# A change to a kernel

A Trainium2 kernel in raw Bass. Each change is traced through the code before it is run; then its result is given, and at the end why.

## The inputs

From the reference program:

~~~python
kernel_name = 'mk_adaln_d1_jaxref_r4_9b2dc8'
~~~

The reference program's inputs, by name, type and shape:

~~~text
L0_attn_x: float32 [4, 512, 512]
L0_attn_ln1_g: float32 [512]
L0_attn_ln1_b: float32 [512]
L0_attn_ln2_g: float32 [512]
L0_attn_ln2_b: float32 [512]
L0_attn_tm_decay: float32 [512]
L0_attn_tm_first: float32 [512]
L0_attn_tm_mk: float32 [1, 1, 512]
L0_attn_tm_mv: float32 [1, 1, 512]
L0_attn_tm_mr: float32 [1, 1, 512]
L0_attn_Wk: float32 [512, 512]
L0_attn_Wv: float32 [512, 512]
L0_attn_Wr: float32 [512, 512]
L0_attn_Wo: float32 [512, 512]
L0_attn_cm_mk: float32 [1, 1, 512]
L0_attn_cm_mr: float32 [1, 1, 512]
L0_attn_Wkey: float32 [2048, 512]
L0_attn_Wval: float32 [512, 2048]
L0_attn_Wcr: float32 [512, 512]
L0_ffn_Wsh_up: float32 [2, 512, 256]
L0_ffn_Wsh_down: float32 [2, 256, 512]
L0_ffn_Wrt_up: float32 [16, 512, 256]
L0_ffn_Wrt_down: float32 [16, 256, 512]
L0_ffn_W_router: float32 [512, 16]
L0_c: float32 [4, 512]
L0_wmod: float32 [512, 3072]
~~~

## The kernel

This version passes the check below. Parts that the changes do not touch are left out, as marked.

~~~python
from contextlib import ExitStack
import concourse.bass as bass
from concourse import mybir
F32 = mybir.dt.float32
F32R = mybir.dt.float32r
BF16 = mybir.dt.bfloat16
I32 = mybir.dt.int32
ALU = mybir.AluOpType
ACT = mybir.ActivationFunctionType
AX = mybir.AxisListType
P = 128
H = 512
KT = H // P
NB = 4
T = 512
TT = T // P
NT = NB * TT
F = 4 * H
MF = F // P
EPS = 1e-5
UNIT = KT * H
HALF = UNIT // 2
NE = 16
NS = NB * T * 2 // P + NE
FULL = NB * T * 2 // P
NSX = NS + 4
RING = 7
# ... lines 28 to 33 stand in the diff
V_MK, V_MV, V_MR, V_CK, V_CR, V_G1, V_B1, V_G2, V_B2, V_FIRST = range(10)
class Count:
    def __init__(self, sem, step=1):
        self.sem, self.step, self.n = sem, step, 0
    def up(self, ins):
        self.n += 1
        ins.then_inc(self.sem, self.step)
        return self.n
def adaln_block(nc, x_d, c_d, wmod_d, vecs_d, wtm_d, wcm_d, wrt_d, wex_d, out_d):
    top = ExitStack()
    with top:
        def sem(name):
            return top.enter_context(nc.semaphore(name))
        def sbuf(stack, name, shape, dt=F32):
            return stack.enter_context(nc.sbuf_tensor(name, shape, dt))
        def psum(stack, name, shape, dt=F32):
            return stack.enter_context(nc.psum_tensor(name, shape, dt))
        mod_s = nc.dram_tensor("mod_s", (6, NB, H), F32).ap()
        h0_s = nc.dram_tensor("h0_s", (NT, P, H), F32).ap()
        x2_s = nc.dram_tensor("x2_s", (NT, P, H), F32).ap()
        x4_s = nc.dram_tensor("x4_s", (NT, P, H), F32).ap()
        h5_s = nc.dram_tensor("h5_s", (NT, P, H), F32).ap()
        h5T_s = nc.dram_tensor("h5T_s", (NB, P, KT, T), F32).ap()
        base_s = nc.dram_tensor("base_s", (NT, P, H), F32).ap()
        xs_s = nc.dram_tensor("xs_s", (NSX * P, H), F32).ap()
        ys_s = nc.dram_tensor("ys_s", (NSX * P, H), F32).ap()
        sr_s = nc.dram_tensor("sr_s", (NT, P, H), F32).ap()
# ... lines 61 to 67 left out
        tab = sbuf(top, "tab", [1, 1, NSX], I32)
# ... lines 69 to 75 left out
        sidx = sbuf(top, "sidx", [1, NSX])
        iot = sbuf(top, "iot", [P, NSX], I32)
# ... lines 78 to 117 left out
        ph1.close()
        ps1.close()
        ph2 = ExitStack()
        cm_w = sbuf(ph2, "cm_w", [P, 8, 2, KT, H], F32R)
        xkr = sbuf(ph2, "xkr", [P, 2, T])
        xk = sbuf(ph2, "xk", [P, 2, KT, T], F32R)
        silu = sbuf(ph2, "silu", [P, NSILU, 2, T], F32R)
        ld = sbuf(ph2, "ld", [P, 2, 2, H])
        bc2 = sbuf(ph2, "bc2", [P, 3, H])
        x4b = sbuf(ph2, "x4b", [P, TT, H])
        h5b = sbuf(ph2, "h5b", [P, 2, H])
        h5T = sbuf(ph2, "h5T", [P, 2, KT, P])
        st5 = sbuf(ph2, "st5", [P, 2, 6])
        mv5 = sbuf(ph2, "mv5", [P, 2, 2])
        rs5 = sbuf(ph2, "rs5", [P, 2])
        ps2 = ExitStack()
        kk_ps = [psum(ps2, f"kk_ps{i}", [P, 512]) for i in range(2)]
        kv_ps = [psum(ps2, f"kv_ps{i}", [P, 512]) for i in range(4)]
        t5_ps = psum(ps2, "t5_ps", [P, KT, P])
        rt_ps = psum(ps2, "rt_ps", [P, NT, NE])
        ph2.close()
        ps2.close()
        ph3 = ExitStack()
        ex_w = sbuf(ph3, "ex_w", [P, RING, 2, UNIT], F32R)
        ht = sbuf(ph3, "ht", [P, 2, KT, T], F32R)
        h5r = sbuf(ph3, "h5r", [P, 2, T])
        mid = sbuf(ph3, "mid", [P, 2, 2, KT, T], F32R)
# ... lines 145 to 151 stand in the diff
        tmp = sbuf(ph3, "tmp", [P, NT, NE])
        red = sbuf(ph3, "red", [P, NT])
        red2 = sbuf(ph3, "red2", [P, NT])
        chosen = sbuf(ph3, "chosen", [P, NT, NE], BF16)
        off = sbuf(ph3, "off", [P, NT + 1, NE])
        ntile = sbuf(ph3, "ntile", [P, NE])
        tends = sbuf(ph3, "tends", [P, NE])
        cmp = sbuf(ph3, "cmp", [1, NSX, NE])
        tabf = sbuf(ph3, "tabf", [1, 4, NSX])
        ps3 = ExitStack()
        up_ps = [psum(ps3, f"up_ps{i}", [P, 512]) for i in range(2)]
        dn_ps = [psum(ps3, f"dn_ps{i}", [P, 512]) for i in range(3)]
        pf_ps = psum(ps3, "pf_ps", [P, 2, NT, NE])
        ph3.close()
        ps3.close()
        ph4 = ExitStack()
        sbuf(ph4, "ex_w4", [P, RING, 2, UNIT], F32R)
        bsb = sbuf(ph4, "bsb", [P, NT, H])
        gb2 = sbuf(ph4, "gb2", [P, NB, H])
        xsb = sbuf(ph4, "xsb", [P, 2, H])
        xsT = sbuf(ph4, "xsT", [P, 2, 2, KT, P], F32R)
        mb = sbuf(ph4, "mb", [P, 2, H // 2])
        mbT = sbuf(ph4, "mbT", [P, 2, 2, 2, P], F32R)
        ysb = sbuf(ph4, "ysb", [P, 2, H])
        g1b = sbuf(ph4, "g1b", [P, 4, H])
        g2b = sbuf(ph4, "g2b", [P, 4, H])
        ps4 = ExitStack()
# ... lines 179 to 193 left out
        s_wlo = sem("s_wlo")
# ... lines 195 to 200 left out
        s_h0st = [sem(f"s_h0st{i}") for i in range(TT)]
# ... lines 202 to 221 left out
        s_sr = sem("s_sr")
        s_srst = [sem("s_srst0"), sem("s_srst1")]
        s_h0r = [sem("s_h0r0"), sem("s_h0r1")]
        s_x2 = sem("s_x2")
        s_x2st = [sem(f"s_x2st{i}") for i in range(TT)]
        s_st3 = sem("s_st3")
        s_rs3 = sem("s_rs3")
        s_xkst = [sem("s_xkst0"), sem("s_xkst1")]
        s_dve = sem("s_dve")
        s_con = sem("s_con")
        s_zero = sem("s_zero")
        s_h5r = [sem("s_h5r0"), sem("s_h5r1")]
        s_hthi = sem("s_hthi")
        s_htlo = sem("s_htlo")
        s_up = sem("s_up")
        s_gelu = sem("s_gelu")
        s_midhi = sem("s_midhi")
        s_midlo = sem("s_midlo")
        s_dn = sem("s_dn")
        s_gsh = sem("s_gsh")
        s_base = sem("s_base")
        s_gb = sem("s_gb")
        s_x4l = [sem("s_x4l0"), sem("s_x4l1")]
        s_basest = [sem("s_basest0"), sem("s_basest1")]
        s_sub = sem("s_sub")
        s_exp = sem("s_exp")
# ... lines 248 to 255 stand in the diff
        s_xs = [sem("s_xs0"), sem("s_xs1")]
        s_tx = sem("s_tx")
        s_txhi = sem("s_txhi")
        s_txlo = sem("s_txlo")
        s_u4 = sem("s_u4")
        s_g4 = sem("s_g4")
        s_tm = sem("s_tm")
        s_tmhi = sem("s_tmhi")
        s_tmlo = sem("s_tmlo")
        s_d4 = sem("s_d4")
        s_y4 = sem("s_y4")
# ... lines 267 to 276 stand in the diff
        s_kk = sem("s_kk")
        s_silu = sem("s_silu")
        s_sihi = sem("s_sihi")
        s_silo = sem("s_silo")
        s_kv = sem("s_kv")
        s_kvr = sem("s_kvr")
        s_ld = [sem("s_ld0"), sem("s_ld1")]
        s_lds = [sem(f"s_lds{i}") for i in range(TT)]
        s_bc2 = sem("s_bc2")
        s_x3 = sem("s_x3")
        s_gx3 = sem("s_gx3")
        s_x4 = sem("s_x4")
        s_st5 = sem("s_st5")
        s_rs5 = sem("s_rs5")
        s_hcb = sem("s_hcb")
        s_h5 = sem("s_h5")
        s_x4st = [sem("s_x4st0"), sem("s_x4st1")]
        s_h5st = [sem("s_h5st0"), sem("s_h5st1")]
        s_t5 = sem("s_t5")
        s_h5T = sem("s_h5T")
        s_h5Tst = [sem("s_h5Tst0"), sem("s_h5Tst1")]
        s_rt = sem("s_rt")
        s_id = sem("s_id")
        order1 = []
        for b in range(NB):
            order1 += [("K", b), ("V", b), ("R", b)]
# ... lines 303 to 309 left out
                turns.append((2, b - 1))
            if b + 1 < NB:
                turns.append((1, b + 1))
        turns.append((2, NB - 1))
        used_by = {"K": s_kw, "V": s_vm, "R": s_sig, "S": s_sr, "O": s_x2}
        block = top.enter_context(nc.Block())
        def mm3(pe, out, lhs, rhs, first, last):
            pe.matmul(out, lhs[0], rhs[0], start=first, stop=False)
            pe.matmul(out, lhs[0], rhs[1], start=False, stop=False)
            return pe.matmul(out, lhs[1], rhs[0], start=False, stop=last)
        w_of = {"K": wkv_w[:, 0], "V": wkv_w[:, 1], "R": wro_w[:, 0], "O": wro_w[:, 1], "S": wro_w[:, 2]}
        w_load_order = ["K", "V", "R", "O", "S"]
        raw_order = [("K", 0), ("V", 0)]
        for b in range(NB):
            raw_order.append(("R", b))
            if b:
                raw_order += [("S", b - 1), ("X", b - 1)]
            if b + 1 < NB:
                raw_order += [("K", b + 1), ("V", b + 1)]
        raw_order += [("S", NB - 1), ("X", NB - 1)]
        split_order = [r for r in raw_order if r[0] != "X"]
        def xk_stored(n):
            return 16 * sum(1 for i in range(n) if i % 2 == (n - 1) % 2 and raw_order[i // KT][0] == "X")
        def cm_half(n):
            n -= 10
            return wcm_d[n // 2, :, (n % 2) * HALF:(n % 2 + 1) * HALF]
# ... lines 336 to 341 stand in the diff
            last = (NB - 1) * MF
            return [(s_kk, last + 4), (s_kv, last + 4), (s_kk, last + 8), (s_kv, last + 8),
                    (s_kv, last + 12), (s_kk, last + 16), (s_kv, last + 16)]
        def cm_unit(u):
            return cm_w[:, UNIT_SLOT[u]]
        def cm_free():
            return [mm_count("K", NB - 1, 3), mm_count("V", NB - 1, 3), mm_count("R", NB - 1, 3),
                    mm_count("O", NB - 1, 3), mm_count("O", NB - 1, 3)] + 3 * [mm_count("S", NB - 1, 3)]
        def raw_count(s, b, k):
            return raw_order.index((s, b)) * KT + k + 1
        def split_count(s, b, k):
            return split_order.index((s, b)) * KT + k + 1
        def hn_count(kind, b, j):
            return turns.index((kind, b)) * TT + j + 1
        def hT_count(kind, b):
            return (turns.index((kind, b)) + 1) * TT
        def stage_index(s, b):
            return order1.index((s, b))
        def mm_count(s, b, j):
            return order1.index((s, b)) * 4 + j + 1
        def mix_slot(s, b):
            return split_order.index((s, b)) % 2
        def bank_free(eng, s, b, j):
            i = stage_index(s, b)
            if i == 0:
                return
# ... lines 368 to 370 left out
        def _(sp):
# ... lines 372 to 377 left out
            def load_x(b, tiles=range(TT)):
                for j in tiles:
                    t = b * TT + j
                    if b:
                        sp.wait_ge(s_h0st[j], 16 * b)
                        sp.wait_ge(s_hn, hn_count(1, b - 1, j))
                    sp.dma_start(xb[:, j], x_d[t]).then_inc(s_x[j], 16)
            def load_bc(b):
# ... lines 386 to 389 left out
                sp.dma_start(ca_bc[:, :], mod_s[1, b:b + 1, :].partition_broadcast(P)).then_inc(s_bc, 16)
                sp.dma_start(sa_bc[:, :], mod_s[0, b:b + 1, :].partition_broadcast(P)).then_inc(s_bc, 16)
            def load_half(n, src):
                if n >= 2:
                    sp.wait_ge(s_whi, n - 1)
                    sp.wait_ge(s_wlo, n - 1)
                sp.dma_start(stage[:, n % 2], src).then_inc(s_stage[n % 2], 16)
            def clear_slots(i):
                n = -(-NSX // NB)
                sp.wait_ge(s_con, 1)
                for q in range(i * n, min(NSX, (i + 1) * n)):
                    for rows_s in (xs_s, ys_s):
                        if rows_s is xs_s or q >= FULL:
                            sp.dma_start(rows_s[q * P:(q + 1) * P, :].rearrange("p (k c) -> p k c", k=KT),
                                         zero[:, :].rearrange("p (k c) -> p k c", k=1).to_broadcast([P, KT, P]))\
                                .then_inc(s_zero, 16)
# ... lines 406 to 411 left out
            for i in (0, 1):
                sp.dma_start(mod_s[i], modr[:, i]).then_inc(s_modst, 16)
# ... lines 414 to 418 left out
            def store_h0(b, tiles=range(TT)):
                for j in tiles:
                    t = b * TT + j
                    sp.wait_ge(s_h0, t + 1)
                    sp.dma_start(h0_s[t], xb[:, j]).then_inc(s_h0st[j], 16)
            def load_h0(b, tiles):
                for j in tiles:
                    t = b * TT + j
                    sp.wait_ge(s_h0st[j], 16 * (b + 1))
# ... lines 428 to 456 left out
            for i in range(2, 6):
                sp.dma_start(mod_s[i], modr[:, i]).then_inc(s_modst, 16)
# ... lines 459 to 508 left out
            def load_bc2(b):
                if b:
                    sp.wait_ge(s_h5, TT * b)
                for i, m in enumerate((2, 4, 3)):
                    sp.dma_start(bc2[:, i], mod_s[m, b:b + 1, :].partition_broadcast(P)).then_inc(s_bc2, 16)
# ... lines 514 to 527 left out
            def store_tile(t):
# ... lines 529 to 532 left out
                sp.dma_start(h5_s[t], h5b[:, t % 2]).then_inc(s_h5st[t % 2], 16)
            def store_h5T(t):
                sp.wait_ge(s_h5T, t + 1)
                j = t % TT
                sp.dma_start(h5T_s[t // TT, :, :, j * P:(j + 1) * P], h5T[:, t % 2]).then_inc(s_h5Tst[t % 2], 16)
            def load_h5r(n):
# ... lines 539 to 541 left out
                if k == 0:
                    for i in range(2):
                        sp.wait_ge(s_h5Tst[i], 32 * (b + 1))
# ... lines 545 to 563 left out
                for j in range(TT):
                    t = b * TT + j
                    store_tile(t)
                    if b == NB - 1 and j < TT - 1:
                        load_h5r(KT + 1 + j)
                    if t >= 1:
                        store_h5T(t - 1)
                if b + 1 < NB:
                    load_bc2(b + 1)
                    load_sr(b + 1)
                if b == NB - 1:
                    store_h5T(NT - 1)
            for i in range(2):
                sp.wait_ge(s_x4st[i], 16 * NT // 2)
                sp.wait_ge(s_h5st[i], 16 * NT // 2)
                sp.wait_ge(s_h5Tst[i], 16 * NT // 2)
            sp.wait_ge(s_h5, NT)
            sp.wait_ge(s_rt, NT)
            def load_gb(b):
                if b:
                    sp.wait_ge(s_gsh, b * TT)
                sp.dma_start(gb_bc[:, :], mod_s[5, b:b + 1, :].partition_broadcast(P)).then_inc(s_gb, 16)
            def load_x4(t):
                if t >= 2:
                    sp.wait_ge(s_base, t - 1)
                sp.dma_start(x4l[:, t % 2], x4_s[t]).then_inc(s_x4l[t % 2], 16)
            def store_base(t):
# ... lines 591 to 599 stand in the diff
            load_gb(0)
            load_x4(0)
            load_x4(1)
            for n in (36, 37):
                load_half(n, ex_half(n))
            for t in range(4):
                load_h5l(t)
            for t in range(NT):
# ... lines 608 to 620 stand in the diff
                    sp.wait_ge(s_basest[0], 16 * TT)
# ... lines 622 to 631 stand in the diff
                return a.rearrange("(s p) h -> s p h", p=P)[bass.ds(q, 1)].rearrange("s p h -> (s p) h")
            def load_xs(q, par, wait=None):
                if wait is not None:
                    sp.wait_ge(s_tx, wait)
                sp.dma_start(xsb[:, par], rows(xs_s, q)).then_inc(s_xs[par], 16)
            def store_y(q, par, count):
                sp.wait_ge(s_y4, count)
# ... lines 639 to 648 stand in the diff
            with sp.Fori(0, pairs) as i:
                load_xs(i * 2 + 4, 0, i * 2 + 3)
                store_y(i * 2, 0, i * 2 + 1 + AHEAD)
                load_xs(i * 2 + 5, 1, i * 2 + 4)
                store_y(i * 2 + 1, 1, i * 2 + 2 + AHEAD)
            store_y(pairs * 2, 0, pairs * 2 + 1 + AHEAD)
            sp.wait_ge(s_yst[0], pairs * 16 + 32)
            sp.sem_inc(s_end, 1)
            sp.wait_ge(s_yst[1], pairs * 16 + 16)
            sp.sem_inc(s_end, 1)
            for t in range(NT):
# ... lines 660 to 666 stand in the diff
                pe.wait_ge(s_wmod[i], 16)
                for k in range(KT):
                    mm = pe.matmul(mm_ps[i % 4][0:NB, :], cT[:, k, :], wmod[:, i, k, :],
                                   start=k == 0, stop=k == KT - 1)
                mm.then_inc(s_modps, 1)
            def turn(kind, b, tiles=range(TT)):
                for j in tiles:
                    n = hn_count(kind, b, j)
                    pe.wait_ge(s_hn, n)
                    if n > 2:
                        pe.wait_ge(s_hT, n - 2)
                    for k in range(KT):
                        mm = pe.transpose(tp_ps[(n - 1) % 2][:, k, :], hn[:, (n - 1) % 2, k * P:(k + 1) * P],
                                          ident[:, :])
                    mm.then_inc(s_tp, 1)
            def channels_out(s, b, tiles=range(KT)):
                m_ = mix[:, mix_slot(s, b)]
                if b == 0:
                    n = 2 * (w_load_order.index(s) + 1)
                    pe.wait_ge(s_whi, n)
                    pe.wait_ge(s_wlo, n)
                for m in tiles:
                    bank_free(pe, s, b, m)
                    for k in range(KT):
                        if m == 0:
                            pe.wait_ge(s_mhi, split_count(s, b, k))
                            pe.wait_ge(s_mlo, split_count(s, b, k))
# ... lines 694 to 697 left out
            def tokens_out(s, b, tiles=range(TT)):
                if b == 0:
                    n = 2 * (w_load_order.index(s) + 1)
                    pe.wait_ge(s_whi, n)
                    pe.wait_ge(s_wlo, n)
# ... lines 703 to 756 left out
            def key(g):
# ... lines 758 to 765 left out
                if b == 0 and m % KT == 0:
                    pe.wait_ge(s_whi, 10 + 2 * (u + 1))
                    pe.wait_ge(s_wlo, 10 + 2 * (u + 1))
# ... lines 769 to 777 left out
            def value(g):
                b, m = divmod(g, MF)
                u = 2 * (m // KT) + 1
                if b == 0 and m % KT == 0:
                    pe.wait_ge(s_whi, 10 + 2 * (u + 1))
                    pe.wait_ge(s_wlo, 10 + 2 * (u + 1))
# ... lines 784 to 814 left out
            def shared_up(b, tiles=range(KT)):
                for m in tiles:
# ... lines 817 to 821 left out
                    if n == 0:
                        pe.wait_ge(s_whi, 28)
                        pe.wait_ge(s_wlo, 28)
# ... lines 825 to 831 left out
            def shared_down(b, tiles=range(TT)):
                if b == 0 and 0 in tiles:
                    pe.wait_ge(s_whi, 30)
                    pe.wait_ge(s_wlo, 30)
# ... lines 836 to 878 left out
            pe.wait_ge(s_pos, 1)
# ... lines 880 to 892 left out
            def up(word, r, par, count, free_count):
                pe.wait_ge(s_exr, word + 1)
# ... lines 895 to 943 left out
        def _(dve):
# ... lines 945 to 950 left out
            def variance(src, st, mv, t, kind, s_out):
                j = t % TT
                if t >= TT:
                    dve.wait_ge(s_out, t - TT + 1)
# ... lines 955 to 957 left out
                dve.tensor_scalar(mv[:, j, 1:2], mv[:, j, 1:2], EPS, None, ALU.add).then_inc(s_out, 1)
# ... lines 959 to 1163 left out
            def weight_lo(n):
                w = ex_w[:, (n - 26) // 2, :, (n % 2) * HALF:(n % 2 + 1) * HALF]
                dve.wait_ge(s_whi, n + 1)
                dve.tensor_tensor(w[:, 1], stage[:, n % 2], w[:, 0].bitcast(F32), ALU.subtract).then_inc(s_wlo, 1)
            def ht_lo(b, tiles):
                for k in tiles:
                    n = b * KT + k
                    dve.wait_ge(s_hthi, n + 1)
                    dve.tensor_tensor(ht[:, 1, k, :], h5r[:, n % 2], ht[:, 0, k, :].bitcast(F32), ALU.subtract)\
                        .then_inc(s_htlo, 1)
            def mid_lo(n):
                b, m = divmod(n, KT)
                dve.wait_ge(s_midhi, n + 1)
                dve.tensor_tensor(mid[:, b % 2, 1, m, :], up_ps[n % 2][:, :], mid[:, b % 2, 0, m, :].bitcast(F32),
                                  ALU.subtract).then_inc(s_midlo, 1)
            def gb_shared(t):
                dve.wait_ge(s_dn, t + 1)
                dve.wait_ge(s_gb, 16 * (t // TT + 1))
                if t >= 2:
                    dve.wait_ge(s_basest[t % 2], 16 * (t // 2))
                dve.tensor_tensor(yb[:, t % 2], dn_ps[t % 3][:, :], gb_bc[:, :], ALU.mult).then_inc(s_gsh, 1)
                dve.wait_ge(s_gsh, t + 1)
                dve.wait_ge(s_x4l[t % 2], 16 * (t // 2 + 1))
                dve.tensor_tensor(yb[:, t % 2], yb[:, t % 2], x4l[:, t % 2], ALU.add).then_inc(s_base, 1)
            def per_token(v):
                return v.rearrange("p (t a) -> p t a", a=1).to_broadcast([P, NT, NE])
            def per_expert(v):
                return v.rearrange("p (a e) -> p a e", a=1).to_broadcast([P, NT, NE])
            def choose(c):
                g = gates[:, c, :]
                done(dve.tensor_reduce(g, pr[:, :, :], AX.X, ALU.max))
                done(dve.tensor_tensor(tmp[:, :, :], pr[:, :, :], per_token(g), ALU.is_equal))
                done(dve.tensor_tensor(tmp[:, :, :], tmp[:, :, :], per_expert(rev[:, :]), ALU.mult))
                done(dve.tensor_reduce(red[:, :], tmp[:, :, :], AX.X, ALU.max))
                done(dve.tensor_tensor(oh[:, c], per_expert(rev[:, :]), per_token(red[:, :]), ALU.is_equal))
# ... lines 1199 to 1204 stand in the diff
            def route_b():
                dve.wait_ge(s_exp, 1)
                done(dve.tensor_reduce(red[:, :], pr[:, :, :], AX.X, ALU.add))
                done(dve.reciprocal(red2[:, :], red[:, :]))
                done(dve.tensor_tensor(pr[:, :, :], pr[:, :, :], per_token(red2[:, :]), ALU.mult))
            def route_c():
                done(dve.scalar_tensor_tensor(out=pr[:, :, :], in0=oh[:, 0], scalar=-2.0, in1=pr[:, :, :],
                                              op0=ALU.mult, op1=ALU.add))
                choose(1)
                dve.tensor_tensor(chosen[:, :, :], oh[:, 0], oh[:, 1], ALU.add).then_inc(s_cho, 1)
            def place_a():
                dve.wait_ge(s_pf, 1)
                done(dve.memset(off[:, 0, :], 0.0))
                for t in range(NT):
                    done(dve.tensor_tensor(off[:, t + 1, :], off[:, t, :], pf_ps[:, 1, t, :], ALU.add))
            def place_b():
                count = off[:, NT, :]
                done(dve.tensor_tensor(tmp[:, 0:NE, :], count.rearrange("p (e a) -> p e a", a=1)
                                       .to_broadcast([P, NE, NE]),
                                       thr[:, :].rearrange("p (a k) -> p a k", a=1).to_broadcast([P, NE, NE]),
                                       ALU.is_gt))
                done(dve.tensor_reduce(ntile[:, :], tmp[:, 0:NE, :], AX.X, ALU.add))
                done(dve.tensor_tensor_scan(tends[:, :], ones16[:, :].to_broadcast([P, NE]), ntile[:, :], 0.0, ALU.mult, ALU.add))
                done(dve.tensor_tensor(ntile[:, :], tends[:, :], ntile[:, :], ALU.subtract))
                done(dve.tensor_scalar(ntile[:, :], ntile[:, :], float(P), None, ALU.mult))
                done(dve.tensor_tensor(off[:, 0:NT, :], off[:, 0:NT, :], per_expert(ntile[:, :]), ALU.add))
# ... lines 1231 to 1236 left out
            def place_d():
                done(dve.tensor_tensor(cmp[:, :, :],
                                       tends[0:1, :].rearrange("p (a e) -> p a e", a=1).to_broadcast([1, NSX, NE]),
                                       sidx[:, :].rearrange("p (s a) -> p s a", a=1).to_broadcast([1, NSX, NE]),
# ... lines 1241 to 1252 left out
                dve.tensor_copy(tend[:, NE:NE + 1], tabf[:, 3, 0:1]).then_inc(s_pos, 1)
# ... lines 1254 to 1265 left out
                    post_d(t - 1)
                if i < TT:
                    mid_lo(i)
            dve.wait_ge(s_wlo, 34)
            weight_lo(34)
            weight_lo(35)
            for m in range(KT):
                mid_lo(KT + m)
            route_a()
            gb_shared(0)
            gb_shared(1)
            weight_lo(36)
            ht_lo(2, [0, 1])
            route_b()
            choose(0)
            ht_lo(2, [2, 3])
            weight_lo(37)
            gb_shared(2)
            gb_shared(3)
            route_c()
            gb_shared(4)
            weight_lo(38)
            gb_shared(5)
            weight_lo(39)
            gb_shared(6)
            gb_shared(7)
# ... lines 1292 to 1300 stand in the diff
                gb_shared(t)
            def turned_lo(par, count):
                dve.wait_ge(s_txhi, count)
                dve.tensor_tensor(xsT[:, par, 1], xs_ps[par][:, :, :], xsT[:, par, 0].bitcast(F32), ALU.subtract)\
                    .then_inc(s_txlo, 1)
            def turned_mid_lo(par, count):
                dve.wait_ge(s_tmhi, count)
                dve.tensor_tensor(mbT[:, par, 1], tm_ps[:, 0:2, :], mbT[:, par, 0].bitcast(F32), ALU.subtract)\
                    .then_inc(s_tmlo, 1)
            def y_out(par, count, stored):
                dve.wait_ge(s_d4, count)
                if stored is not None:
                    dve.wait_ge(s_yst[par], stored)
                dve.tensor_copy(ysb[:, par], dn4_ps[par][:, :]).then_inc(s_y4, 1)
            dve.sem_inc(s_y4, AHEAD)
            dve.sem_inc(s_yst[1], 16)
            dve.sem_inc(s_yst[0], 16)
            turned_lo(0, 1)
            turned_lo(1, 2)
            turned_mid_lo(0, 1)
            pairs = dve.value_load(tend[0:1, NE:NE + 1], min_val=NE // 2, max_val=NS // 2)
            with dve.Fori(0, pairs) as i:
                turned_lo(0, i * 2 + 3)
                y_out(0, i * 2 + 1, i * 16 + 16)
                turned_mid_lo(1, i * 2 + 2)
                turned_lo(1, i * 2 + 4)
                y_out(1, i * 2 + 2, i * 16 + 16)
                turned_mid_lo(0, i * 2 + 3)
            y_out(0, pairs * 2 + 1, pairs * 16 + 16)
            for t in range(NT):
                b = t // TT
# ... lines 1332 to 1340 stand in the diff
            act.wait_ge(s_small, 48)
            act.activation(sgc[:, :, :], cT[:, :, :], ACT.Sigmoid).then_inc(s_csil, 1)
            def weight_hi(n):
                act.wait_ge(s_stage[n % 2], 16 * (n // 2 + 1))
                if n < 10:
                    w = w_of[w_load_order[n // 2]]
                elif n >= 26:
                    u = (n - 26) // 2
                    w = ex_w[:, u].rearrange("p i (k c) -> p i k c", c=H)
                    act.wait_ge(*ex_free()[u])
                else:
                    w = cm_unit((n - 10) // 2)
                    act.wait_ge(s_mm, cm_free()[(n - 10) // 2])
                k0 = (n % 2) * KT // 2
                act.activation(w[:, 0, k0:k0 + KT // 2, :], stage[:, n % 2].rearrange("p (k c) -> p k c", c=H),
                               ACT.Copy).then_inc(s_whi, 1)
            def to_hT(kind, b, tiles=range(TT)):
                g, o = (V_G1, V_B1) if kind == 1 else (V_G2, V_B2)
                i = turns.index((kind, b))
                if i:
                    k0, b0 = turns[i - 1]
                    last = ("R", b0) if k0 == 1 else ("X", b0)
                    act.wait_ge(s_raw, raw_count(*last, KT - 1))
                for j in tiles:
                    n = hn_count(kind, b, j)
                    act.wait_ge(s_tp, n)
# ... lines 1367 to 1486 left out
            def to_h5T(t):
                act.wait_ge(s_t5, t + 1)
                if t >= 2:
                    act.wait_ge(s_h5Tst[t % 2], 16 * (t // 2))
# ... lines 1491 to 1542 left out
            act.activation(pr[:, :, :], lg[:, :, :], ACT.Exp).then_inc(s_exp, 1)
            weight_hi(37)
            ht_hi(2)
            weight_hi(38)
            weight_hi(39)
            gelu(2)
            ht_hi(3)
            gelu(3)
            def turned_hi(par, count):
                act.wait_ge(s_tx, count)
                act.activation(xsT[:, par, 0], xs_ps[par][:, :, :], ACT.Copy).then_inc(s_txhi, 1)
            def gelu4(par, count):
                act.wait_ge(s_u4, count)
                act.activation(mb[:, par], up4_ps[par][:, 0:H // 2], ACT.Gelu).then_inc(s_g4, 1)
            def turned_mid_hi(par, count):
                act.wait_ge(s_tm, count)
                act.activation(mbT[:, par, 0], tm_ps[:, 0:2, :], ACT.Copy).then_inc(s_tmhi, 1)
            turned_hi(0, 1)
            gelu4(0, 1)
            turned_hi(1, 2)
            turned_mid_hi(0, 1)
            pairs = act.value_load(tend[0:1, NE:NE + 1], min_val=NE // 2, max_val=NS // 2)
            with act.Fori(0, pairs) as i:
                gelu4(1, i * 2 + 2)
                turned_hi(0, i * 2 + 3)
                turned_mid_hi(1, i * 2 + 2)
                gelu4(0, i * 2 + 3)
# ... lines 1570 to 1576 stand in the diff
            pool.memset(ident[:, :], 0.0).then_inc(s_id, 1)
            pool.wait_ge(s_id, 1)
            pool.affine_select(out=ident[:, :], in_=ident[:, :], compare_op=ALU.not_equal, fill=1.0, base=0,
                               pattern=[[-1, P]], channel_multiplier=1).then_inc(s_const, 1)
            pool.memset(zero[:, :], 0.0).then_inc(s_con, 1)
            pool.memset(onesb[:, :], 1.0).then_inc(s_con, 1)
            pool.memset(upper[:, :], 1.0).then_inc(s_con, 1)
            pool.memset(ones16[:, :], 1.0).then_inc(s_con, 1)
            pool.iota(iot[:, 0:NE], [[128, NE]], base=0, channel_multiplier=0).then_inc(s_con, 1)
            pool.wait_ge(s_con, 5)
            pool.tensor_copy(thr[:, :], iot[:, 0:NE]).then_inc(s_con, 1)
            pool.affine_select(out=upper[:, :], in_=upper[:, :], compare_op=ALU.is_gt, fill=0.0, base=0,
                               pattern=[[1, P]], channel_multiplier=-1).then_inc(s_con, 1)
            pool.wait_ge(s_con, 7)
            pool.memset(thr[:, 0:1], -1.0).then_inc(s_con, 1)
            pool.iota(iot[:, 0:NE], [[-1, NE]], base=NE, channel_multiplier=0).then_inc(s_con, 1)
            pool.wait_ge(s_con, 9)
            pool.tensor_copy(rev[:, :], iot[:, 0:NE]).then_inc(s_con, 1)
            pool.wait_ge(s_con, 10)
            pool.iota(iot[:, :], [[1, NSX]], base=0, channel_multiplier=0).then_inc(s_con, 1)
            pool.wait_ge(s_con, 11)
            pool.tensor_copy(sidx[:, :], iot[0:1, :]).then_inc(s_con, 1)
            pool.memset(neghalf[:, :], -0.5).then_inc(s_id, 1)
            pool.wait_ge(s_id, 2)
            def weight_lo(n):
                if n < 10:
                    w = w_of[w_load_order[n // 2]]
# ... lines 1604 to 1609 left out
                pool.tensor_tensor(w[:, 1, k0:k0 + KT // 2, :], stage[:, n % 2].rearrange("p (k c) -> p k c", c=H),
                                   w[:, 0, k0:k0 + KT // 2, :].bitcast(F32), ALU.subtract).then_inc(s_wlo, 1)
            def rsqrt(rs, mv, b, j, s_in, s_out):
                pool.wait_ge(s_in, b * TT + j + 1)
                pool.tensor_tensor(rs[:, j:j + 1], mv[:, j, 1:2], neghalf[:, :], ALU.pow).then_inc(s_out, 1)
# ... lines 1615 to 1707 left out
                    pool.wait_ge(s_hcb, t - 1)
                pool.tensor_tensor(rs5[:, t % 2:t % 2 + 1], mv5[:, t % 2, 1:2], neghalf[:, :], ALU.pow)\
                    .then_inc(s_rs5, 1)
                pool.wait_ge(s_hcb, t + 1)
                pool.tensor_tensor(h5b[:, t % 2], h5b[:, t % 2], bc2[:, 2], ALU.add).then_inc(s_h5, 1)
            def posts(b):
                for i in range(TT + 1):
                    if i < TT:
                        post(b * TT + i)
                    if i:
                        post_norm(b * TT + i - 1)
            xk_lo(0)
            for n in range(14, 18):
                weight_lo(n)
            for n in range(18, 26):
                weight_lo(n)
            for b in range(NB):
                if b:
                    xk_lo(b)
                    posts(b - 1)
            for n in range(26, 34):
                weight_lo(n)
            def ht_lo(b):
                for k in range(KT):
                    n = b * KT + k
                    pool.wait_ge(s_hthi, n + 1)
# ... lines 1734 to 1752 stand in the diff
                e = PRE + n // 2
                pool.dma_start(stage[:, n % 2], wex_d[2 + e, :, (n % 2) * HALF:(n % 2 + 1) * HALF])\
                    .then_inc(s_exs[n % 2], 16)
            def expert_split(n):
                e = PRE + n // 2
                pool.wait_ge(s_exs[n % 2], 16 * (n // 2 + 1))
                if n % 2 == 0:
                    if e < RING:
                        pool.wait_ge(s_dn, NT)
                    else:
                        end = pool.value_load(tend[0:1, e - RING:e - RING + 1], min_val=1, max_val=NS)
                        pool.wait_ge(s_d4, end)
                half = slice((n % 2) * HALF, (n % 2 + 1) * HALF)
                hi, lo = (ex_w[:, ring_slot(e), i, half] for i in range(2))
                pool.tensor_tensor(hi, stage[:, n % 2], zero[:, 0:1].to_broadcast([P, HALF]), ALU.add).then_inc(s_exd, 1)
                pool.wait_ge(s_exd, 2 * n + 1)
                pool.tensor_tensor(lo, stage[:, n % 2], hi.bitcast(F32), ALU.subtract).then_inc(s_exd, 1)
                if n % 2:
# ... lines 1771 to 1778 stand in the diff
                    expert_load(n + 2)
# ... lines 1780 to 1786 stand in the diff
                        .then_inc(s_scat[t % 4], 16)
def kernel(**inputs):
    import numpy as np
    import concourse.bacc as bacc
    from concourse import mybir as mb
    from concourse.bass_utils import run_bass_kernel_spmd as run
    def tiled(w):
        k, n = w.shape
        return np.ascontiguousarray(w.reshape(k // 128, 128, n).transpose(1, 0, 2).reshape(128, -1))
    g = {k.removeprefix("L0_"): np.asarray(v) for k, v in inputs.items()}
    x = g["attn_x"].reshape(16, 128, 512)
    c = np.ascontiguousarray(g["c"].T.reshape(4, 128, 4).transpose(1, 0, 2))
    wmod = np.stack([tiled(g["wmod"][:, i * 512:(i + 1) * 512]).reshape(128, 4, 512) for i in range(6)])
    names = ["tm_mk", "tm_mv", "tm_mr", "cm_mk", "cm_mr", "ln1_g", "ln1_b", "ln2_g", "ln2_b", "tm_first"]
    vecs = np.ascontiguousarray(np.stack([g["attn_" + n].reshape(4, 128).T for n in names], axis=1))
    wtm = np.stack([tiled(g["attn_" + n].T) for n in ("Wk", "Wv", "Wr", "Wo", "Wcr")])
    wkey = g["attn_Wkey"].T
    wval = g["attn_Wval"].T
    wcm = np.stack([tiled(w) for j in range(4) for w in (wkey[:, j * 512:(j + 1) * 512], wval[j * 512:(j + 1) * 512])])
    up = [g["ffn_Wsh_up"].transpose(1, 0, 2).reshape(512, 512)]
    down = [g["ffn_Wsh_down"].reshape(512, 512)]
    wex = np.stack([tiled(up[0]), tiled(down[0])] +
                   [np.concatenate([tiled(g["ffn_Wrt_up"][e]), tiled(g["ffn_Wrt_down"][e])], axis=1) for e in range(16)])
    ins = {"x": x, "c": c, "wmod": wmod, "vecs": vecs, "wtm": wtm, "wcm": wcm,
           "wrt": tiled(g["ffn_W_router"]).reshape(128, 4, 16), "wex": wex}
    nc = bacc.Bacc("TRN2", target_bir_lowering=False, num_devices=1)
# ... lines 1813 to 1821 left out
~~~

## The check

Each version is built for the chip and then run in the instruction-level simulator with its race detector on. The run must end, and the outputs must be finite and agree with the reference within bounds. A version can fail by a data race, a semaphore race, a deadlock, NaN or inf, wrong values, a read of memory that it has not written, or a refusal by the build. The simulator fills memory that was never written with NaN and refuses most reads of bytes that still belong to an earlier tile. The race detector takes semaphore waits and drains, with what follows from them, as order. Queue order serves between TensorE's matmuls and transposes, except in the row-tile case below; on another engine it does not order a compute instruction's write after an earlier compute instruction's read, whatever the distance. It also counts as data races, when nothing orders them, two engines on one PSUM bank and 32-partition quadrant, reads included; two matmuls from different row tiles of one tiling mode into one bank and quadrant; and two Pool instructions in which different Q7 cores both read or both write the same 16 partitions, the cores being counted from each operand's start partition. A wait on an engine's compute instruction covers its earlier compute instructions. Most reads of SBUF or PSUM bytes last written under another tensor's name are refused, padding included.

## Change 1, to the kernel above

~~~diff
--- before.py
+++ after.py
@@ -28,6 +28,7 @@
 BASE = 2
 PRE = RING - BASE
 AHEAD = 2
+NH5 = 6
 NSILU = 4
 UNIT_SLOT = [0, 1, 2, 3, 7, 4, 5, 6]
 PP0 = -1e38
@@ -145,7 +146,7 @@
         yb = sbuf(ph3, "yb", [P, 2, H])
         x4l = sbuf(ph3, "x4l", [P, 2, H])
         gb_bc = sbuf(ph3, "gb_bc", [P, H])
-        h5l = sbuf(ph3, "h5l", [P, 4, H])
+        h5l = sbuf(ph3, "h5l", [P, NH5, H])
         lg = sbuf(ph3, "lg", [P, NT, NE])
         pr = sbuf(ph3, "pr", [P, NT, NE])
         oh = sbuf(ph3, "oh", [P, 2, NT, NE])
@@ -248,8 +249,8 @@
         s_cho = sem("s_cho")
         s_pf = sem("s_pf")
         s_pos = sem("s_pos")
-        s_h5l = [sem(f"s_h5l{i}") for i in range(4)]
-        s_scat = [sem(f"s_scat{i}") for i in range(4)]
+        s_h5l = [sem(f"s_h5l{i}") for i in range(NH5)]
+        s_scat = [sem(f"s_scat{i}") for i in range(NH5)]
         s_exr = sem("s_exr")
         s_exs = [sem("s_exs0"), sem("s_exs1")]
         s_exd = sem("s_exd")
@@ -267,10 +268,9 @@
         s_yst = [sem("s_yst0"), sem("s_yst1")]
         s_end = sem("s_end")
         s_bsl = sem("s_bsl")
-        s_gb2 = sem("s_gb2")
         s_o1 = sem("s_o1")
         s_o4 = sem("s_o4")
-        s_out = [sem(f"s_out{i}") for i in range(4)]
+        s_out = s_h0st
         s_xkr = [sem("s_xkr0"), sem("s_xkr1")]
         s_xkhi = sem("s_xkhi")
         s_xklo = sem("s_xklo")
@@ -336,6 +336,8 @@
         def ex_half(n):
             n -= 26
             return wex_d[n // 2, :, (n % 2) * HALF:(n % 2 + 1) * HALF]
+        def h5l_uses(i):
+            return len(range(i, NT, NH5))
         def ring_slot(e):
             return (BASE + e) % RING
         def ex_free():
@@ -591,9 +593,9 @@
                 sp.wait_ge(s_base, t + 1)
                 sp.dma_start(base_s[t], yb[:, t % 2]).then_inc(s_basest[t % 2], 16)
             def load_h5l(t):
-                if t >= 4:
-                    sp.wait_ge(s_scat[t % 4], 32 * (t // 4))
-                sp.dma_start(h5l[:, t % 4], h5_s[t]).then_inc(s_h5l[t % 4], 16)
+                if t >= NH5:
+                    sp.wait_ge(s_scat[t % NH5], 32 * (t // NH5))
+                sp.dma_start(h5l[:, t % NH5], h5_s[t]).then_inc(s_h5l[t % NH5], 16)
             def load_base(b):
                 sp.dma_start(bsb[:, b * TT:(b + 1) * TT], base_s[b * TT:(b + 1) * TT].rearrange("t p h -> p t h"))\
                     .then_inc(s_bsl, 16)
@@ -608,13 +610,13 @@
                 store_base(t)
                 if t + 2 < NT:
                     load_x4(t + 2)
+                if t % TT == TT - 2 and t + 2 < NT:
+                    load_gb(t // TT + 1)
                 for n in {0: (8, 9), 1: (10, 11), 4: (12,), 5: (13,), 6: (14,), 7: (15,)}.get(t, ()):
                     load_h5r(n)
                 if t < 2:
                     load_half(38 + t, ex_half(38 + t))
-                if t % TT == TT - 1 and t + 1 < NT:
-                    load_gb(t // TT + 1)
-                for n in {7: (4, 5, 6, 7), 8: (8, 9), 9: (10, 11), 10: (12, 13), 11: (14, 15)}.get(t, ()):
+                for n in {2: (4, 5), 8: (6, 7, 8), 9: (9, 10), 10: (11, 12), 11: (13, 14, 15)}.get(t, ()):
                     load_h5l(n)
                 if t == 3 * TT:
                     sp.wait_ge(s_up, NT)
@@ -622,10 +624,8 @@
                     sp.wait_ge(s_basest[1], 16 * TT)
                     load_base(0)
                     load_base(1)
-            for i in range(4):
-                sp.wait_ge(s_scat[i], 32 * NT // 4)
-            for i in range(2):
-                sp.wait_ge(s_basest[i], 16 * NT // 2)
+            for i in range(NH5):
+                sp.wait_ge(s_scat[i], 32 * h5l_uses(i))
             sp.wait_ge(s_dn, NT)
             sp.wait_ge(s_zero, 16 * (2 * NSX - FULL))
             def rows(a, q):
@@ -639,10 +639,12 @@
                 sp.dma_start(rows(ys_s, q), ysb[:, par]).then_inc(s_yst[par], 16)
             load_xs(0, 0)
             load_xs(1, 1)
+            for i in range(2):
+                sp.wait_ge(s_basest[i], 16 * NT // 2)
             load_base(2)
             load_base(3)
             for b in range(NB):
-                sp.dma_start(gb2[:, b], mod_s[5, b:b + 1, :].partition_broadcast(P)).then_inc(s_gb2, 16)
+                sp.dma_start(gb2[:, b], mod_s[5, b:b + 1, :].partition_broadcast(P)).then_inc(s_bsl, 16)
             load_xs(2, 0, 1)
             load_xs(3, 1, 2)
             pairs = sp.value_load(tend[0:1, NE:NE + 1], min_val=NE // 2, max_val=NS // 2)
@@ -660,7 +662,7 @@
                 sp.wait_ge(s_o4, t + 1)
                 sp.dma_start(out_d[t], g1b[:, t % 4]).then_inc(s_out[t % 4], 16)
             for i in range(4):
-                sp.wait_ge(s_out[i], 16 * NT // 4)
+                sp.wait_ge(s_out[i], 16 * (NB + NT // 4))
         @block.tensor
         def _(pe):
             def modulation(i):
@@ -1199,6 +1201,8 @@
             def route_a():
                 dve.wait_ge(s_con, 12)
                 dve.wait_ge(s_rt, NT)
+                for i in range(2):
+                    dve.wait_ge(s_h5Tst[i], 16 * NT // 2)
                 done(dve.tensor_copy(lg[:, :, :], rt_ps[:, :, :]))
                 done(dve.tensor_reduce(red[:, :], lg[:, :, :], AX.X, ALU.max))
                 dve.tensor_tensor(lg[:, :, :], lg[:, :, :], per_token(red[:, :]), ALU.subtract).then_inc(s_sub, 1)
@@ -1292,9 +1296,12 @@
             for m, step in enumerate((place_a, place_b, place_c, place_d)):
                 mid_lo(2 * KT + m)
                 step()
-            ht_lo(3, range(KT))
-            for t in range(2 * TT, 3 * TT):
-                gb_shared(t)
+            gb_shared(8)
+            ht_lo(3, [0, 1])
+            gb_shared(9)
+            ht_lo(3, [2, 3])
+            gb_shared(10)
+            gb_shared(11)
             for m in range(KT):
                 mid_lo(3 * KT + m)
             for t in range(3 * TT, NT):
@@ -1332,9 +1339,9 @@
                 dve.wait_ge(s_o1, t + 1)
                 done(dve.scalar_tensor_tensor(out=g1b[:, t % 4], in0=g2b[:, t % 4], scalar=gates[:, 1, t:t + 1],
                                               in1=g1b[:, t % 4], op0=ALU.mult, op1=ALU.add))
-                dve.wait_ge(s_gb2, 16 * NB)
+                dve.wait_ge(s_bsl, 32 * NB)
                 done(dve.tensor_tensor(g1b[:, t % 4], g1b[:, t % 4], gb2[:, b], ALU.mult))
-                dve.wait_ge(s_bsl, 16 * NB)
+                dve.wait_ge(s_bsl, 32 * NB)
                 dve.tensor_tensor(g1b[:, t % 4], g1b[:, t % 4], bsb[:, t], ALU.add).then_inc(s_o4, 1)
         @block.scalar
         def _(act):
@@ -1570,7 +1577,7 @@
                 turned_hi(1, i * 2 + 4)
                 turned_mid_hi(0, i * 2 + 3)
             for t in range(NT):
-                act.wait_ge(s_scat[t % 4], 32 * (NT // 4 + t // 4 + 1))
+                act.wait_ge(s_scat[t % 4], 32 * (h5l_uses(t % 4) + t // 4 + 1))
                 act.activation(g1b[:, t % 4], g1b[:, t % 4], ACT.Copy, scale=gates[:, 0, t:t + 1]).then_inc(s_o1, 1)
         @block.gpsimd
         def _(pool):
@@ -1734,19 +1741,13 @@
                     pool.tensor_tensor(ht[:, 1, k, :], h5r[:, n % 2], ht[:, 0, k, :].bitcast(F32), ALU.subtract)\
                         .then_inc(s_htlo, 1)
             def scatter(t):
-                pool.wait_ge(s_h5l[t % 4], 16 * (t // 4 + 1))
+                pool.wait_ge(s_h5l[t % NH5], 16 * (t // NH5 + 1))
                 for c in range(2):
                     pool.indirect_dma_start(xs_s, bass.IndirectOffsetOnAxis(ap=pos[:, c, t:t + 1], axis=0),
-                                            h5l[:, t % 4], None).then_inc(s_scat[t % 4], 16)
+                                            h5l[:, t % NH5], None).then_inc(s_scat[t % NH5], 16)
             ht_lo(0)
             posts(NB - 1)
             ht_lo(1)
-            pool.wait_ge(s_pos, 1)
-            pool.wait_ge(s_zero, 16 * (2 * NSX - FULL))
-            for t in range(NT):
-                scatter(t)
-            pool.wait_ge(s_wlo, 40)
-            pool.sem_inc(s_exr, 8 * PRE)
             def expert_load(n):
                 if n >= 2:
                     pool.wait_ge(s_exd, 2 * (n - 1))
@@ -1771,8 +1772,14 @@
                     pool.wait_ge(s_exd, 2 * n + 2)
                     pool.sem_inc(s_exr, 8)
             halves = 2 * (NE - PRE)
+            pool.wait_ge(s_wlo, 40)
             expert_load(0)
             expert_load(1)
+            pool.wait_ge(s_pos, 1)
+            pool.wait_ge(s_zero, 16 * (2 * NSX - FULL))
+            for t in range(NT):
+                scatter(t)
+            pool.sem_inc(s_exr, 8 * PRE)
             for n in range(halves):
                 expert_split(n)
                 if n + 2 < halves:
@@ -1780,7 +1787,7 @@
             pool.wait_ge(s_end, 2)
             for t in range(NT):
                 if t >= 4:
-                    pool.wait_ge(s_out[t % 4], 16 * (t // 4))
+                    pool.wait_ge(s_out[t % 4], 16 * (NB + t // 4))
                 for c, buf in ((0, g1b), (1, g2b)):
                     pool.indirect_dma_start(buf[:, t % 4], None, ys_s,
                                             bass.IndirectOffsetOnAxis(ap=pos[:, c, t:t + 1], axis=0))\
~~~

### Trace

1. Hunks in order.
 - `NH5 = 6`.
 - `h5l` goes from 4 to 6 slots (+4096 bytes in ph3).
 - `s_h5l` and `s_scat` become 6 each, `s_gb2` is removed and `s_out = s_h0st`.
 - `h5l_uses` is new.
 - `load_h5l` is indexed by NH5.
 - `load_gb` moves to t%4==2, with a new `load_h5l` schedule.
 - The final `s_scat` waits change, and the `s_basest` waits move below `load_xs(0/1)`.
 - gb2 loads now count on `s_bsl`, and the final `s_out` count changes.
 - `route_a` gains `s_h5Tst` waits.
 - DVE interleaves `gb_shared(8..11)` with `ht_lo(3)`.
 - `s_bsl` thresholds and ACT's `s_scat` threshold change.
 - Pool's `scatter` is re-indexed, and `expert_load(0/1)` moves before the scatters.
 - The `s_out` wait before the gathers changes.

2. Space in ph3, bytes per partition.
 - ex_w 114688, ht 16384, h5r 4096, mid 32768: 167936.
 - yb 4096, x4l 4096, gb_bc 2048: 178176.
 - h5l 12288: 190464.
 - lg, pr, oh 4096: 194560.
 - tmp 1024, red and red2 128, chosen 512, off 1088, ntile and tends 128, cmp 3328, tabf 832: 201600.
 - The Trainium skill gives about 208 KiB usable, so about 11,200 is left for `top`.
 - `stage` takes 8192 if it is a top buffer. ident and zero take 1024, and tab, sidx and iot 624. That leaves about 1,400 for small tables whose lines are left out. They look like roughly 1.4 KB. The total cannot be formed; the margin is thin and stays a risk.

3. Semaphore total: +2 +2 −1 −4, five fewer. No shortage.

4. Slot counts of `h5l`.
 - Loads run 0-3, then (4,5) at t=2, (6,7,8) at 8, (9,10) at 9, (11,12) at 10, (13,14,15) at 11. Each tile is loaded once.
 - t=6 waits `s_scat[0]` 32, which is scatter(0). t=12 waits 64, scatters 0 and 6. t=15 waits `s_scat[3]` 64, scatters 3 and 9.
 - Pool's wait `16 * (t // NH5 + 1)` gives 16, 32, 48 for 0, 6, 12.
 - `h5l_uses` is 3,3,3,3,2,2, so the final waits are 96 and 64. ACT's t=0 wait is 32*(3+0+1)=128: 96 from scatters plus two gathers. t=15 waits 32*7=224 = 96+4*32. The counts close.

5. `s_out` aliasing. `store_h0` increments `s_h0st[j]` once per batch, 64 in all. Pool at t=4 waits 16*5=80, one output store past 64; the final wait is 16*8=128. Only `store_h0` and the output store are printed as incrementers, and `load_x` tests 16*b, consistent with that.

6. `s_bsl`: four base loads plus four gb2 loads give 128 = `32 * NB`. DVE waits for the full sum both times, so partial DMA increments cannot satisfy it early.

7. `load_gb` at t=2 waits `s_gsh` 4. gb_shared(3) needs x4 tile 3 (loaded at t=1) and store 1 (issued). weight_lo(37), before gb_shared(2), needs half 37 and h5r 10 and 11, all issued by t=1. At t=6 it waits 8: x4 tile 7 was loaded at t=5, and store 5 was issued. `gb_bc` is overwritten only after its last reader's count. No cycle here.

8. Is `gb_shared(8)` before `ht_lo(3)` a deadlock?
 - It needs `s_gb` 48, x4 tile 8 and store 6. SP issues all at t=6 before `load_h5r(14)`, which presumably needs htlo progress.
 - It also needs `s_dn` 9, so PE must run tile 0 of `shared_down(2)` before any `shared_up(3)`. The PE order (lines 836 to 878) is left out.
 - Printed evidence: gb_shared(11) precedes mid_lo(12), and only two up banks exist, so down(2) must precede up(3) tile 2. Likewise gb_shared(0) already precedes ht_lo(2), so down(0) begins before up(2). This pattern favours the new order but does not prove it for up(3) tiles 0 and 1.

9. Pool order. `s_wlo` 40 needs DVE weight_lo(39), which precedes the place steps and needs only SP's t=1 work. No wait on that path needs a scatter. `stage` is free at wlo 40, since each weight_lo follows its weight_hi. `sem_inc(s_exr, 8*PRE)` still comes after that wait.

10. Moved ph3 buffers, taking both phases from one base.
 - ph2: ld 167936, bc2 176128, x4b 182272, h5b 190464, h5T 194560 to 198656.
 - h5l slots 4 and 5 lie on x4b tiles 2 and 3. SP has waited `s_x4st` in full and `s_h5` NT before any `load_h5l`.
 - lg and pr now lie on h5b slot 0, oh on slot 1, and red (195584) on h5T slot 0. `route_a` writes lg and red, and `store_h5T(14)` may still be reading h5T. The added `s_h5Tst` 128 waits on both slots close that, and SP issues those stores without needing `route_a`.
 - lg over `store_tile(14)`'s h5 read has no printed `s_h5st` wait on DVE. Before the change, lg lay on x4b tile 2 and red on h5b slot 0, also under tile-14 stores with no printed DVE wait. Either an unseen line orders them, or a wait on a later DMA of SP's queue counts for the earlier one. On that reading, h5T store 15 follows h5 stores 14 and 15 and covers them.
 - oh is first written in choose(0), after gb_shared(0) waits on `s_gb`, which follows SP's full waits.

11. Moved `s_basest` waits.
 - xsb (155648) lies on mid, whose PE readers are covered by `s_dn` NT. xs_s contents are covered by the `s_scat` and `s_zero` waits.
 - mb starts at 167936, exactly yb slot 0, and mbT slot 0 on yb slot 1. Can gelu4(0,1) write mb while base store 14 still reads yb?
 - gelu4 follows `s_u4`, the turned halves, and `s_xs[0]` from load_xs(0). That load is issued on SP's queue after base stores 14 and 15, but no printed wait for `s_basest` to reach 128 precedes it now.
 - The Trainium skill warns that completion is not FIFO per issuing engine, so on silicon this pair is not ordered by the load.
 - By what step 10 shows the former layout seemed to need, the later load's wait probably covers the earlier stores. This is the weakest access of the change, closed only on that reading.

12. load_base(2) and (3) read base_s after the moved waits, so the DRAM order is kept. bsb tiles 8 to 15 lie on h5r and mid, free at `s_dn` NT. g1b and g2b lie on h5l, lg, pr and oh, and their gathers follow `s_end`.

13. All printed counts agree. Open points are the base-store overlap of step 11, the unseen PE order of step 8, and the thin space of step 2. The riskiest new access is gelu4's write of mb over yb. The line that should close it is `load_xs(0, 0)`, queued behind the stores and waited through `s_xs[0]`. The added `s_h5Tst` wait, needed exactly for the stores queued after the last load that DVE already follows, fits the same reading. A pass is the likelier forecast, with a data race next.

Verdict before the run: it passes the check (chance of passing: 63 in 100).

### Result

The version passed the check.

## Why change 1 passed

A near version failed with a data race:

~~~text
RaceCondition: Single-core race (core 0)
WRITE(red) without proper synchronization with prior op READ(h5T) that updates s_h5Tst0 to 128, but this WRITE only waited on s_h5Tst0 >= 112. The prior op is SDMA packets on HWDGE queue of SP (qSPDynamicHW) engines 0,1,2,3,4,5,6,7,8,9,10,11,12,13,14,15 (#357 on engine 0).
Prior Instruction I-732 :  SP DMACopy wait:S[s_h5T]>=15 out=[dt.float32@h5T_s_set+786688:[[512, 512], [1, 1], [1, 128]]] in=[dt.float32@h5T_set:[[1024, 128], [128, 4], [1, 128]]] queue=qSPDynamicHW mode=Copy oob_is_err=True cce_op=AluOpType.bypass single_packet=False ant_dge_precooked=False  update:S[s_h5Tst0]+=16
[cut]
~~~

From that version to this one:

~~~diff
--- before.py
+++ after.py
@@ -611,10 +611,10 @@
                 if t + 2 < NT:
                     load_x4(t + 2)
+                if t % TT == TT - 2 and t + 2 < NT:
+                    load_gb(t // TT + 1)
                 for n in {0: (8, 9), 1: (10, 11), 4: (12,), 5: (13,), 6: (14,), 7: (15,)}.get(t, ()):
                     load_h5r(n)
                 if t < 2:
                     load_half(38 + t, ex_half(38 + t))
-                if t % TT == TT - 1 and t + 1 < NT:
-                    load_gb(t // TT + 1)
                 for n in {2: (4, 5), 8: (6, 7, 8), 9: (9, 10), 10: (11, 12), 11: (13, 14, 15)}.get(t, ()):
                     load_h5l(n)
@@ -1202,4 +1202,6 @@
                 dve.wait_ge(s_con, 12)
                 dve.wait_ge(s_rt, NT)
+                for i in range(2):
+                    dve.wait_ge(s_h5Tst[i], 16 * NT // 2)
                 done(dve.tensor_copy(lg[:, :, :], rt_ps[:, :, :]))
                 done(dve.tensor_reduce(red[:, :], lg[:, :, :], AX.X, ALU.max))
~~~

The easiest place to break was the shift caused by two more `h5l` slots. Every ph3 tensor declared after `h5l` moves up 4096 bytes. If ph2 and ph3 start at one base, `red` lands at 195584, inside `h5T` slot 0 (194560 to 196608). `store_h5T(14)` can still be reading that slot when `route_a` starts. `s_rt` shows that the tensor engine finished, not that the store did.

The line that keeps it right is `dve.wait_ge(s_h5Tst[i], 16 * NT // 2)`. Eight stores per slot at 16 give 128.

The near version lacked it, and its message names the pair: `WRITE(red)` against `READ(h5T)` by I-732, whose update takes `s_h5Tst0` to 128 while the write had waited only for 112. The diff's other lines move `load_gb`, which touches neither tensor. I-732 waits `s_h5T` >= 15, so it is tile 14. The 112 agrees with `act.wait_ge(s_h5Tst[t % 2], 16 * (t // 2))` at t = 14, likely inherited through the `s_rt` chain.

The deciding rule comes from the check and the message: a compute write over a DMA's source must be ordered after that DMA's full count, or that of a later DMA of its queue on the same engines. The Trainium skill agrees that only the full increment of 16 means a DMA is complete. Before the change `red` lay at 191488, on `h5b`, and so clear of `h5T`.

The trace in hindsight. The forecast was right. Step 10 decided it: it placed `red` on `h5T` slot 0 and closed it with the added 128 waits.

Step 3 is false: "five fewer". 2 + 2 − 1 − 4 is −1, one fewer.

Step 11 is false in "on silicon this pair is not ordered by the load". The skill's counterexample is a later k = 1 DMA. These 128-partition copies have k = 16, and each engine's increment lands after that engine's earlier writes.

Step 9 is false in "needs only SP's t=1 work". On DVE's queue `weight_lo(39)` follows `gb_shared(5)`, which needs the `load_gb` of t=2 and, from t=3, x4 tile 5 and base store 3. None of these waits for a scatter, so the step's conclusion stands.

Step 8 rested on the left-out PE order, step 2 on unseen table sizes, and steps 10 and 11 on a guessed reading of the checker's rule. The pass settles space, that order and the overlaps for this build and simulator; the chip was not run.

To carry over. When a tensor in a reused memory phase grows, recompute the offsets of every tensor declared after it. For each new overlap, check that the first writer waits for the full count of the last DMA still reading the old tensor, or of a later DMA of its queue on the same engines.
